# A change to a kernel

A Trainium2 kernel in Tile for eight cores. Each change is traced through the code before it is run; then its result is given, and at the end why.

## The inputs

From the reference program:

~~~python
kernel_name = 'mk_perceiver_d1_seqx_r8_e1b402'
~~~

The reference program's inputs, by name, type and shape, before any split over the cores:

~~~text
x: bfloat16 [4, 128, 128]
ctx_1024: bfloat16 [4, 2048, 128]
fside_BxSxS2_0: bfloat16 [4, 128, 2048]
mask_Bx1x1xS2_ff0: bfloat16 [4, 1, 1, 2048]
L0_xattn_Wq: bfloat16 [4, 128, 16, 64]
L0_xattn_Wk: bfloat16 [4, 128, 16, 64]
L0_xattn_Wv: bfloat16 [4, 128, 16, 64]
L0_xattn_Wo: bfloat16 [4, 16, 64, 128]
L0_xattn_Wth: bfloat16 [4, 1, 32]
L0_xattn_bth: bfloat16 [4, 32]
L0_xattn_Wto: bfloat16 [4, 32, 1]
L0_xattn_bto: bfloat16 [4, 1]
L0_xattn_Wf1: bfloat16 [4, 128, 512]
L0_xattn_bf1: bfloat16 [4, 512]
L0_xattn_Wf2: bfloat16 [4, 512, 128]
L0_xattn_bf2: bfloat16 [4, 128]
L0_attn_Wq: bfloat16 [16, 128, 8]
L0_attn_bq: bfloat16 [16, 8]
L0_attn_Wk: bfloat16 [16, 128, 8]
L0_attn_bk: bfloat16 [16, 8]
L0_attn_Wv: bfloat16 [16, 128, 8]
L0_attn_bv: bfloat16 [16, 8]
L0_attn_Wo: bfloat16 [128, 128]
L0_attn_bo: bfloat16 [128]
L0_ffn_gate_w: bfloat16 [8, 128]
L0_ffn_w1: bfloat16 [8, 128, 512]
L0_ffn_b1: bfloat16 [8, 512]
L0_ffn_w2: bfloat16 [8, 512, 128]
L0_ffn_b2: bfloat16 [8, 128]
~~~

## The kernel

This version passes the check below.

~~~python
import concourse.bass as bass
from concourse import mybir
BF = mybir.dt.bfloat16
F32 = mybir.dt.float32
HF = mybir.dt.float16
I32 = mybir.dt.int32
AF = mybir.ActivationFunctionType
ALU = mybir.AluOpType
AX = mybir.AxisListType
L = 4
NT = 16
G = 2
def input_shard_spec():
    b = ("core_a", "core_b")
    h = ("core_a", "core_b", "hbm")
    return {
        "x": (b, "hbm", None),
        "ctx_1024": (b, None, None),
        "fside_BxSxS2_0": (b, "hbm", None),
        "mask_Bx1x1xS2_ff0": (b, None, None, None),
        "L0_xattn_Wq": (None, None, h, None),
        "L0_xattn_Wk": (None, None, h, None),
        "L0_xattn_Wv": (None, None, h, None),
        "L0_xattn_Wo": (None, h, None, None),
    }
def bc(ap, axis, n):
    a = ap.unsqueeze(axis)
    shape = list(a.shape)
    shape[axis] = n
    return a.to_broadcast(shape)
def kernel(tc, ins, outs):
    nc = tc.nc
    V, S, P, T = nc.vector, nc.scalar, nc.gpsimd, nc.tensor
    out = outs[0]
    ins = {k: v[tuple(slice(None) for _ in v.shape)] for k, v in ins.items()}
    out = out[:, :, :]
    from contextlib import ExitStack
    with ExitStack() as es:
        const = es.enter_context(tc.sbuf_pool(name="const", bufs=1))
        wk = es.enter_context(tc.sbuf_pool(name="wk", bufs=2))
        psS = es.enter_context(tc.psum_pool(name="psS", bufs=2))
        psA = es.enter_context(tc.psum_pool(name="psA", bufs=1))
        psM = es.enter_context(tc.psum_pool(name="psM", bufs=2))
        R_BF1, R_MASK, R_BF2 = 12, 28, 44
        R_BQ, R_BK, R_B1, R_GW, R_BO = 0, 1, 2, 34, 42
        xin = const.tile([128, 128], BF, name="xin")
        rows = const.tile([128, 128], BF, name="rows")
        rows2 = const.tile([128, 128], BF, name="rows2")
        V.memset(rows[:], 0.0)
        V.memset(xin[:], 0.0)
        dbc = const.tile([128, G, 4, 8, 512], BF, name="dbc")
        fs = ins["fside_BxSxS2_0"]
        fnat = wk.tile([128, 2048], BF, tag="mk", name="fnat", bufs=3)
        V.memset(fnat[64:128, :], 0.0)
        def load_dbc(g, ch, n):
            for j in range(4):
                r = 32 * g + 8 * j
                nc.sync.dma_start(
                    out=dbc[32 * j:32 * j + 32, g, ch, 0:n, :],
                    in_=bc(fs[0, r:r + n, 512 * ch:512 * ch + 512], 0, 32))
        for i, n in enumerate(("L0_xattn_Wth", "L0_xattn_bth", "L0_xattn_Wto")):
            src = ins[n].flatten().rearrange("(l k) -> l k", l=4)
            nc.sync.dma_start(out=rows[4 * i:4 * i + 4, :].rearrange("l (j k) -> l j k", j=4),
                              in_=bc(src, 1, 4))
        nc.sync.dma_start(out=fnat[0:64, :], in_=fs[0, :, :])
        S.dma_start(out=rows[R_BF1:R_BF1 + 16, :],
                    in_=ins["L0_xattn_bf1"].flatten().rearrange("(r c) -> r c", c=128))
        S.dma_start(out=rows[R_BF2:R_BF2 + 4, :], in_=ins["L0_xattn_bf2"][:, :])
        S.dma_start(out=xin[0:64, :], in_=ins["x"][0, :, :])
        hw = wk.tile([128, 4, L, 128], BF, tag="mkp", name="hw", bufs=2)
        for i, n in enumerate(("L0_xattn_Wq", "L0_xattn_Wk", "L0_xattn_Wv")):
            nc.sync.dma_start(out=hw[:, i], in_=ins[n].rearrange("l d n h -> d l (n h)"))
        nc.sync.dma_start(out=hw[:, 3], in_=ins["L0_xattn_Wo"].rearrange("l n h d -> (n h) l d"))
        mkb = const.tile([128, NT], BF, name="mkb")
        P.dma_start(out=mkb[:].rearrange("p (c i) -> p c i", i=4),
                    in_=ins["mask_Bx1x1xS2_ff0"].flatten().rearrange("(c p i) -> p c i", p=128, i=4))
        bto = const.tile([128, L], BF, name="bto")
        P.dma_start(out=bto[:], in_=bc(ins["L0_xattn_bto"].flatten(), 0, 128))
        for ch in range(4):
            load_dbc(0, ch, 4)
        ctxn = const.tile([128, NT, 128], BF, name="ctxn")
        nc.sync.dma_start(out=ctxn[:].rearrange("p (c i) d -> p c i d", i=4), in_=ins["ctx_1024"][0].rearrange("(c p i) d -> p c i d", p=128, i=4))
        wf1 = const.tile([128, L, 512], BF, name="wf1")
        wf2 = const.tile([128, L, 4, 128], BF, name="wf2")
        def load_ffn(l):
            nc.sync.dma_start(out=wf1[:, l], in_=ins["L0_xattn_Wf1"][l])
            nc.sync.dma_start(out=wf2[:, l], in_=ins["L0_xattn_Wf2"][l].rearrange("(c p) d -> p c d", p=128))
        load_dbc(1, 0, 4)
        load_dbc(1, 1, 4)
        load_ffn(0)
        load_dbc(1, 2, 4)
        load_dbc(1, 3, 4)
        for l in range(1, L):
            load_ffn(l)
        aw = const.tile([128, 3, 16, 8], BF, name="aw")
        for i, n in enumerate(("L0_attn_Wq", "L0_attn_Wk", "L0_attn_Wv")):
            nc.sync.dma_start(out=aw[:, i], in_=ins[n].rearrange("h d k -> d h k"))
        awo = const.tile([128, 128], BF, name="awo")
        nc.sync.dma_start(out=awo[:], in_=ins["L0_attn_Wo"][:, :])
        abv = const.tile([128, 128], BF, name="abv")
        nc.sync.dma_start(out=abv[:], in_=bc(ins["L0_attn_bv"].flatten(), 0, 128))
        eb2 = const.tile([128, 128], BF, name="eb2")
        P.memset(eb2[:], 0.0)
        P.memset(rows2[:], 0.0)
        nc.sync.dma_start(out=eb2[0:8, :], in_=ins["L0_ffn_b2"][:, :])
        nc.sync.dma_start(out=rows2[R_BQ:R_BQ + 1, :], in_=ins["L0_attn_bq"].flatten().unsqueeze(0))
        nc.sync.dma_start(out=rows2[R_BK:R_BK + 1, :], in_=ins["L0_attn_bk"].flatten().unsqueeze(0))
        nc.sync.dma_start(out=rows2[R_BO:R_BO + 1, :], in_=ins["L0_attn_bo"].flatten().unsqueeze(0))
        nc.sync.dma_start(out=rows2[R_B1:R_B1 + 32, :], in_=ins["L0_ffn_b1"].flatten().rearrange("(r c) -> r c", c=128))
        nc.sync.dma_start(out=rows2[R_GW:R_GW + 8, :], in_=ins["L0_ffn_gate_w"][:, :])
        ones = const.tile([128, 128], F32, name="ones")
        V.memset(ones[:], 1.0)
        idf = const.tile([128, 128], F32, name="idf")
        P.affine_select(out=idf[:], in_=ones[:], pattern=[[-1, 128]], compare_op=ALU.is_equal,
                        fill=0.0, base=0, channel_multiplier=1)
        idb = const.tile([128, 128], BF, name="idb")
        V.tensor_copy(idb[:], idf[:])
        idh = const.tile([128, 128], HF, name="idh")
        V.tensor_copy(idh[:], idf[:])
        blk4 = const.tile([128, 4], F32, name="blk4")
        V.tensor_reduce(out=blk4[:], in_=idf[:].rearrange("p (j k) -> p j k", j=4), axis=AX.X, op=ALU.add)
        hm = const.tile([128, 8], BF, name="hm")
        hmt = const.tile([128, 16], F32, name="hmt")
        V.tensor_reduce(out=hmt[:], in_=idf[:].rearrange("p (j k) -> p j k", j=16), axis=AX.X, op=ALU.add)
        V.tensor_add(out=hm[:], in0=hmt[:, 0:8], in1=hmt[:, 8:16])
        selI = const.tile([128, 64], HF, name="selI")
        V.tensor_add(out=selI[:], in0=idf[:, 0:64], in1=idf[:, 64:128])
        half = const.tile([128, 2], F32, name="half")
        V.memset(half[:, 0:1], 0.5)
        V.memset(half[:, 1:2], -0.5)
        mean = const.tile([128, 128], F32, name="mean")
        V.memset(mean[:], 1.0 / 128)
        cen = const.tile([128, 128], F32, name="cen")
        V.tensor_sub(out=cen[:], in0=idf[:], in1=mean[:])
        def misc(shape, dt):
            return psM.tile(shape, dt, tag="misc", name="misc")
        pc = const.tile([128, 128], F32, name="pc")
        t_ = misc([128, 128], BF)
        T.transpose(t_[:], rows[:], idb[:])
        V.tensor_copy(pc[:], t_[:])
        def small(shape, name):
            return const.tile(shape, F32, name=name)
        w_, b_, c_ = pc[:, 0:4], pc[:, 4:8], pc[:, 8:12]
        rw = small([128, L], "rw")
        V.reciprocal(rw[:], w_)
        tau = small([128, L], "tau")
        V.scalar_tensor_tensor(out=tau[:], in0=b_, scalar=-1.0, in1=rw[:], op0=ALU.mult, op1=ALU.mult)
        V.tensor_scalar(out=tau[:], in0=tau[:], scalar1=3.0e38, scalar2=-3.0e38, op0=ALU.min, op1=ALU.max)
        gt = small([128, L], "gt")
        V.tensor_scalar(out=gt[:], in0=w_, scalar1=0.0, scalar2=None, op0=ALU.is_gt)
        lt = small([128, L], "lt")
        V.tensor_scalar(out=lt[:], in0=w_, scalar1=0.0, scalar2=None, op0=ALU.is_lt)
        sg = small([128, L], "sg")
        V.tensor_sub(out=sg[:], in0=gt[:], in1=lt[:])
        cf = small([128, 2, L], "cf")
        V.tensor_mul(out=cf[:], in0=pc[:, 0:8].rearrange("p (a l) -> p a l", a=2), in1=bc(c_, 1, 2))
        vals = small([128, 2, L], "vals")
        V.tensor_mul(out=vals[:], in0=cf[:], in1=bc(lt[:], 1, 2))
        zb = small([128, L], "zb")
        V.tensor_scalar(out=zb[:], in0=w_, scalar1=0.0, scalar2=None, op0=ALU.is_equal)
        V.tensor_mul(out=zb[:], in0=zb[:], in1=c_)
        rb = small([128, L], "rb")
        V.tensor_scalar_max(rb[:], b_, 0.0)
        V.tensor_mul(out=zb[:], in0=zb[:], in1=rb[:])
        V.tensor_add(out=vals[:, 1], in0=vals[:, 1], in1=zb[:])
        V.tensor_mul(out=cf[:], in0=cf[:], in1=bc(sg[:], 1, 2))
        chi = const.tile([128, 2, L], BF, name="chi")
        V.tensor_copy(chi[:], cf[:])
        clo = small([128, 2, L], "clo")
        V.tensor_sub(out=clo[:], in0=cf[:], in1=chi[:])
        coef = const.tile([128, L, 4, 4], BF, name="coef")
        for a in range(2):
            V.tensor_tensor(out=coef[:, :, 2 * a, :], in0=bc(chi[:, a, :], 2, 4), in1=bc(blk4[:], 1, L), op=ALU.mult)
            V.tensor_tensor(out=coef[:, :, 2 * a + 1, :], in0=bc(clo[:, a, :], 2, 4), in1=bc(blk4[:], 1, L), op=ALU.mult)
        quart = const.tile([128, 128], BF, name="quart")
        V.memset(quart[:], 0.25)
        vh = const.tile([128, 2, 8], BF, name="vh")
        V.tensor_copy(vh[:, 0], vals[:].rearrange("p a l -> p (a l)"))
        V.tensor_sub(out=vh[:, 1], in0=vals[:].rearrange("p a l -> p (a l)"), in1=vh[:, 0])
        off_ = misc([128, 8], F32)
        for a in range(2):
            T.matmul(off_[:], lhsT=quart[:], rhs=vh[:, a], start=(a == 0), stop=(a == 1))
        offs = small([128, 2, L], "offs")
        V.tensor_copy(offs[:], off_[:].rearrange("p (a l) -> p a l", a=2))
        V.tensor_add(out=offs[:, 1], in0=offs[:, 1], in1=bto[:])
        fw = const.tile([128, L, 8, 2, 2, 128], HF, name="fw")
        hT3 = wk.tile([128, L, 3, 128], BF, tag="mkp", name="hT3", bufs=2)
        fm2 = [wk.tile([128, 2, 2, 2, 128], HF, tag="hs", name="fm") for l in range(2)]
        fm = [fm2[l // 2][:, l % 2] for l in range(L)]
        def fuse(l):
            t_ = misc([128, 3, 128], BF)
            for i in range(3):
                T.transpose(t_[:, i], hw[:, i, l], idb[:])
            S.copy(hT3[:, l], t_[:])
            for a in range(2):
                t_ = misc([128, 2, 128], F32)
                r = slice(64 * a, 64 * a + 64)
                T.matmul(t_[:, 0], lhsT=hT3[r, l, 0], rhs=hT3[r, l, 1], start=True, stop=True)
                T.matmul(t_[:, 1], lhsT=hT3[r, l, 2], rhs=hw[r, 3, l], start=True, stop=True)
                S.mul(fm[l][:, 0, a], t_[:, 0], 0.125)
                S.copy(fm[l][:, 1, a], t_[:, 1])
        def gather(layers):
            fwr = [fw[:, l].rearrange("p r a h c -> p r (a h c)") for l in layers]
            with tc.collective(replica_groups=[list(range(8))], shared_outs=fwr, sems=len(layers)) as cc:
                for i, l in enumerate(layers):
                    cc.remote_dma_broadcast_einops(fwr[i], fm[l].rearrange("p a h c -> p (a h c)"),
                                                   remote_sem=cc.sems[i], repeat="R p f -> S p R f")
                for i, l in enumerate(layers):
                    cc.wait_inc(cc.sems[i], 16, acquire=[fwr[i]])
        fuse(0)
        gather([0])
        def spread(g, eng):
            bsel = wk.tile([128, 4, 4, 32], BF, tag="E", name="bsel", bufs=8)
            V.tensor_copy(bsel[:], bc(idf[:, 32 * g:32 * g + 32].rearrange("p (j o q) -> p o q j", o=2, q=4)[:, 1], 3, 32))
            for ch in range(4):
                for f_ in range(4, 8):
                    t_ = psS.tile([128, 512], F32, tag="sp", name="bd")
                    T.matmul(t_[:], lhsT=bsel[:, f_ - 4].rearrange("p j k -> p (j k)"), rhs=fnat[:, 512 * ch:512 * ch + 512],
                             start=True, stop=True)
                    eng[f_ % 2](dbc[:, g, ch, f_, :], t_[:])
        spread(0, (V.tensor_copy, S.copy))
        dT = const.tile([128, NT, 64], BF, name="dT")
        for i in range(0, NT, 8):
            t_ = misc([128, 8, 128], BF)
            for k in range(8):
                c_ = 512 * ((i + k) // 4) + (i + k) % 4
                T.transpose(t_[:, k, :], fnat[:, c_:c_ + 509:4], idb[:])
            V.tensor_copy(dT[:, i:i + 8, :], t_[:, :, 0:64])
        ctxT = const.tile([128, NT, 128], BF, name="ctxT")
        ctxa = const.tile([128, NT, 130], BF, name="ctxa")
        em = const.tile([128, NT], F32, name="em")
        def prep_ctx():
            for i in range(0, NT, 8):
                t_ = misc([128, 8, 128], BF)
                for k in range(8):
                    T.transpose(t_[:, k, :], ctxn[:, i + k, :], idb[:])
                (V.tensor_copy if i else S.copy)(ctxT[:, i:i + 8, :], t_[:])
            S.activation(em[:], mkb[:], AF.Exp)
            P.tensor_tensor(out=ctxa[:, :, 0:128], in0=ctxn[:], in1=bc(em[:], 2, 128), op=ALU.mult)
            V.tensor_copy(ctxa[:, :, 128], em[:])
        xT = const.tile([128, 64], F32, name="xT")
        t_ = misc([128, 128], BF)
        T.transpose(t_[:], xin[:], idb[:])
        V.tensor_copy(xT[:], t_[:, 0:64])
        bf1b = const.tile([128, 16], BF, name="bf1b")
        V.tensor_copy(bf1b[:], pc[:, R_BF1:R_BF1 + 16])
        nb1 = const.tile([128, 16], F32, name="nb1")
        V.tensor_scalar_mul(nb1[:], pc[:, R_BF1:R_BF1 + 16], -1.0)
        c2 = const.tile([128, L], F32, name="c2")
        def prep_c2(l):
            t_ = misc([128, 1], F32)
            for c in range(4):
                T.matmul(t_[:], lhsT=wf2[:, l, c], rhs=bf1b[:, 4 * l + c:4 * l + c + 1], start=(c == 0), stop=(c == 3))
            V.tensor_add(out=c2[:, l:l + 1], in0=t_[:], in1=pc[:, R_BF2 + l:R_BF2 + l + 1])
        xfin = const.tile([128, 64], F32, name="xfin")
        rcp = const.tile([128, L, G, 4], F32, name="rcp")
        okm = const.tile([128, 80], F32, name="okm")
        mcols = mkb[:]
        V.tensor_scalar(out=okm[:, 32:48], in0=mcols, scalar1=-20.0, scalar2=None, op0=ALU.is_ge)
        V.scalar_tensor_tensor(out=okm[:, 48:64], in0=mcols, scalar=20.0, in1=okm[:, 32:48], op0=ALU.is_le, op1=ALU.mult)
        V.scalar_tensor_tensor(out=okm[:, 32:48], in0=mcols, scalar=-1000.0, in1=okm[:, 48:64], op0=ALU.is_le, op1=ALU.add)
        mneg = const.tile([128, L], F32, name="mneg")
        def bias_f(l, g, done):
            for ch in range(4):
                ps = psA.tile([128, 4, 4, 4, 8], F32, tag="mlp", name="mlp", bufs=2)
                for hh in range(2):
                    src = dbc[:, g, ch, 4 * hh:4 * hh + 4, :]
                    mk = wk.tile([128, 4, 512], BF, tag="mk", name="mk", bufs=3)
                    V.tensor_scalar(out=mk[:], in0=src, scalar1=tau[:, l:l + 1], scalar2=None, op0=ALU.is_gt)
                    for fp in range(4):
                        for i in range(4):
                            T.matmul(ps[:, i, :, :, 4 * hh + fp], lhsT=mk[:, fp, i:512:4],
                                     rhs=coef[:, l], start=True, stop=True)
                    yield
                psv = ps[:].rearrange("p i c j f -> p c i (j f)")
                lo = wk.tile([128, 2, 4, 32], F32, tag="lo", name="lo", bufs=2)
                for a in range(2):
                    S.activation(lo[:, a], psv[:, 2 * a + 1], AF.Identity, bias=offs[:, a, l:l + 1])
                ab = wk.tile([128, 2, 4, 32], F32, tag="ab", name="ab", bufs=3)
                V.tensor_tensor(out=ab[:], in0=lo[:], in1=psv[:, 0:4:2], op=ALU.add)
                P.tensor_mul(out=ab[:, 0], in0=ab[:, 0], in1=dT[:, 4 * ch:4 * ch + 4, 32 * g:32 * g + 32])
                first = g == 0 and ch == 0
                f = wk.tile([128, 4, 32], F32, tag="f", name="f", bufs=3)
                if first:
                    mx = wk.tile([128, 1], F32, tag="mx", name="mx")
                    V.tensor_tensor_reduce(out=f[:], in0=ab[:, 0], in1=ab[:, 1], op0=ALU.add, op1=ALU.max,
                                           scale=1.0, scalar=-3.0e38, accum_out=mx[:])
                    mt = misc([128, 128], F32)
                    T.transpose(mt[:], bc(mx[:, 0], 1, 128), idf[:])
                    V.tensor_reduce(out=mneg[:, l:l + 1], in_=mt[:], axis=AX.X, op=ALU.max, negate=True)
                else:
                    P.tensor_tensor(out=f[:], in0=ab[:, 0], in1=ab[:, 1], op=ALU.add)
                done(ch, f)
                yield
        def bias_block(l, g, E):
            def done(ch, f):
                S.activation(E[:, 4 * ch:4 * ch + 4, :], f[:], AF.Exp, bias=mneg[:, l:l + 1])
            yield from bias_f(l, g, done)
        sqp = [const.tile([128, 128], F32, name=f"sqp{i}") for i in range(3)]
        for t in sqp:
            P.memset(t[:], 0.0)
        def norm(x, kind, slot, *dsts):
            n = x.shape[-1]
            pp = misc([128, 256], F32)
            T.matmul(pp[:, 0:n], lhsT=cen[:], rhs=x, start=True, stop=True)
            sq = sqp[slot]
            S.activation(sq[:, 0:n], pp[:, 0:n], AF.Square)
            T.matmul(pp[:, 64:65], lhsT=sq[:], rhs=mean[:, 0:1], start=True, stop=True)
            xc = wk.tile([128, 64], F32, tag="xc", name="xc", bufs=3)
            S.copy(xc[:, 0:n], pp[:, 0:n])
            nr = wk.tile([128, 2], F32, tag="nr", name="nr", bufs=3)
            v, r = nr[:, 0:1], nr[:, 1:2]
            V.tensor_scalar_add(v, pp[:, 64:65], 1e-5 if kind == "ln" else 0.0)
            P.tensor_tensor(out=r, in0=v, in1=half[:, 1:2] if kind == "ln" else half[:, 0:1], op=ALU.pow)
            if kind == "n":
                V.tensor_scalar_add(r, r, 1e-6)
                V.reciprocal(r, r)
            dg = wk.tile([128, 64], F32, tag="dg", name="dg", bufs=3)
            V.tensor_scalar_mul(dg[:, 0:n], idf[:, 0:n], r)
            T.matmul(pp[:, 128:128 + n], lhsT=ones[:], rhs=dg[:, 0:n], start=True, stop=True)
            for d in dsts:
                V.tensor_tensor(out=d, in0=pp[:, 128:128 + n], in1=xc[:, 0:n], op=ALU.mult)
        def head(l, k, h):
            return fw[:, l, h // 2, k, h % 2]
        def queries(l, g, x):
            xn = wk.tile([128, 32], HF, tag=f"xn{g}", name="xn")
            norm(x, "n", g, xn[:])
            qq = misc([128, 16, 32], F32)
            for h in range(16):
                T.matmul(qq[:, h], lhsT=head(l, 0, h), rhs=xn[:], start=True, stop=True)
            qs = wk.tile([128, 512], HF, tag=f"qs{g}", name="qs")
            S.copy(qs[:], qq[:].rearrange("p h f -> p (h f)"))
            return qs
        def pv_step(pv, pt, i, t):
            for b in range(4):
                T.matmul(pv[:, b // 2, (b % 2) * 129:(b % 2) * 129 + 129], lhsT=pt[:, i, b * 128:(b + 1) * 128],
                         rhs=ctxa[:, t, 0:129], start=(t == 0 and b % 2 == 0), stop=(t == NT - 1 and b % 2 == 1),
                         skip_group_check=True)
        def attend(l, g, qs, E, pv):
            for tp in range(NT // 2):
                es_ = wk.tile([128, 2, 512], HF, tag="es", name="es", bufs=3)
                for i in range(2):
                    t = 2 * tp + i
                    sp = psS.tile([128, 512], F32, tag="sp", name="sp")
                    T.matmul(sp[:], lhsT=ctxT[:, t, :], rhs=qs[:], start=True, stop=True)
                    S.activation(es_[:, i, :], sp[:], AF.Exp)
                pt = wk.tile([128, 2, 512], HF, tag="pt", name="pt", bufs=3)
                V.tensor_tensor(out=pt[:].rearrange("p i (h f) -> p i h f", f=32),
                                in0=es_[:].rearrange("p i (h f) -> p i h f", f=32),
                                in1=bc(E[:, 2 * tp:2 * tp + 2, :], 2, 16), op=ALU.mult)
                for i in range(2):
                    pv_step(pv, pt, i, 2 * tp + i)
                yield
        def post(l, g, pv, x, rc):
            pvv = pv[:, :, 0:258].rearrange("p a (b c) -> p a b c", b=2)
            V.reciprocal(rc.rearrange("p (a b) -> p a b", a=2), pvv[:, :, :, 128])
            un = wk.tile([128, 4, 128], HF, tag="un", name="un")
            V.tensor_tensor(out=un[:].rearrange("p (a b) c -> p a b c", a=2), in0=pvv[:, :, :, 0:128],
                            in1=bc(rc.rearrange("p (a b) -> p a b", a=2), 3, 128), op=ALU.mult)
            ut = misc([128, 4, 128], HF)
            for b in range(4):
                T.transpose(ut[:, b, :], un[:, b, :], idh[:])
            uT = wk.tile([128, 512], HF, tag="uT", name="uT")
            S.copy(uT[:], ut[:].rearrange("p b c -> p (b c)"))
            yp = misc([128, 32], F32)
            for h in range(16):
                T.matmul(yp[:], lhsT=head(l, 1, h), rhs=uT[:, 32 * h:32 * h + 32], start=(h == 0), stop=(h == 15))
            x1 = wk.tile([128, 32], F32, tag=f"x{g}", name="x1", bufs=3)
            V.tensor_add(out=x1[:], in0=x, in1=yp[:])
            xn = wk.tile([128, 32], HF, tag=f"xn{g}", name="xn")
            norm(x1[:], "n", g, xn[:])
            hp = misc([128, 4, 32], F32)
            for c in range(4):
                T.matmul(hp[:, c, :], lhsT=wf1[:, l, c * 128:(c + 1) * 128], rhs=xn[:], start=True, stop=True)
            hT = wk.tile([128, 4, 32], HF, tag=f"hT{g}", name="hT")
            V.tensor_tensor(out=hT[:], in0=hp[:], in1=bc(nb1[:, 4 * l:4 * l + 4], 2, 32), op=ALU.max)
            yp = misc([128, 32], F32)
            for c in range(4):
                T.matmul(yp[:], lhsT=wf2[:, l, c], rhs=hT[:, c], start=(c == 0), stop=(c == 3))
            if l == L - 1:
                x2 = xfin[:, 32 * g:32 * g + 32]
            else:
                x2 = wk.tile([128, 32], F32, tag=f"x{g}", name="x2", bufs=3)[:]
            V.scalar_tensor_tensor(out=x2, in0=yp[:], scalar=c2[:, l:l + 1], in1=x1[:], op0=ALU.add, op1=ALU.add)
            return x2
        x0 = const.tile([128, 64], F32, name="x0")
        norm(xT[:], "ln", 2, x0[:])
        Es = [[wk.tile([128, NT, 32], BF, tag="E", name="E", bufs=8) for g in range(G)] for l in range(L)]
        for l in range(1, L):
            fuse(l)
        gather([1, 2, 3])
        prep_ctx()
        for _ in bias_block(0, 0, Es[0][0]):
            pass
        xs = [x0[:, 32 * g:32 * g + 32] for g in range(G)]
        qs = [queries(0, g, xs[g]) for g in range(G)]
        spread(1, (S.copy, V.tensor_copy))
        blocks = [(l, g) for l in range(L) for g in range(G)]
        def fills():
            for l, g in blocks[1:]:
                yield from bias_block(l, g, Es[l][g])
        fill = fills()
        for n, (l, g) in enumerate(blocks):
            pv = psA.tile([128, 2, 512], F32, tag="pv", name="pv")
            for k, _ in enumerate(attend(l, g, qs[g], Es[l][g], pv)):
                for _ in range(2 if n == 0 or k < 4 else 1):
                    next(fill, None)
            if g == 0:
                prep_c2(l)
            xs[g] = post(l, g, pv, xs[g], rcp[:, l, g])
            if l + 1 < L:
                qs[g] = queries(l + 1, g, xs[g])
        for _ in fill:
            pass
        ew1, ew2 = [], []
        for i in range(2):
            t = wk.tile([128, 4, 512], BF, tag="mk", name="ew1", bufs=3)
            nc.sync.dma_start(out=t[:], in_=ins["L0_ffn_w1"][4 * i:4 * i + 4].rearrange("e d f -> d e f"))
            ew1.append(t)
        for i in range(2):
            t = wk.tile([128, 4, 4, 128], BF, tag="mkp", name="ew2", bufs=2)
            for q in range(4):
                nc.sync.dma_start(out=t[:, q], in_=ins["L0_ffn_w2"][4 * i + q].rearrange("(c p) d -> p c d", p=128))
            ew2.append(t)
        mT = const.tile([128, 64], HF, name="mT")
        x1 = const.tile([128, 64], F32, name="x1f")
        norm(xfin[:], "n", 2, x1[:])
        V.tensor_add(out=x1[:], in0=x1[:], in1=xT[:])
        norm(x1[:], "ln", 2, mT[:])
        every = const.tile([128, 8, 64], HF, name="every")
        with tc.collective(replica_groups=[list(range(8))], shared_outs=[every[:]], sems=1) as cc:
            (recv,) = cc.sems
            cc.remote_dma_broadcast_einops(every[:], mT[:], remote_sem=recv, repeat="R p f -> S p R f")
            cc.wait_inc(recv, 16, acquire=[every[:]])
        pid = nc.partition_id()
        pc2 = const.tile([128, 128], F32, name="pc2")
        t_ = misc([128, 128], BF)
        T.transpose(t_[:], rows2[:], idb[:])
        V.tensor_copy(pc2[:], t_[:])
        cmw = const.tile([128, 192], F32, name="cmw")
        P.memset(cmw[:], 0.0)
        for hg in range(2):
            P.affine_select(out=cmw[64 * hg:64 * hg + 64, :], in_=cmw[64 * hg:64 * hg + 64, :], pattern=[[-1, 192]],
                            compare_op=ALU.is_ge, fill=-1e9, base=64, channel_multiplier=1)
        cm = const.tile([128, 128], BF, name="cm")
        V.tensor_copy(cm[:], cmw[:, bass.ds((1 - pid % 2) * 64, 128)])
        QS = const.tile([128, 2, 64], HF, name="QS")
        P.memset(QS[:], 0.0)
        C = const.tile([128, 2, 8, 8], HF, name="C")
        P.memset(C[:], 0.0)
        VV = const.tile([128, 8, 17], HF, name="VV")
        P.memset(VV[:], 1.0)
        xa = const.tile([128, 64], F32, name="xa")
        V.tensor_scalar_add(xa[:], x1[:], pc2[:, R_BO:R_BO + 1])
        awf = aw[:].rearrange("p a h k -> p a (h k)")
        qp = misc([128, 64], F32)
        T.matmul(qp[:], lhsT=awf[:, 0, :], rhs=mT[:], start=True, stop=True)
        isq = float(1.0 / (8.0 ** 0.5))
        for hg in range(2):
            ps_ = slice(64 * hg, 64 * hg + 64)
            V.tensor_scalar(out=QS[ps_, hg, :], in0=qp[ps_, :], scalar1=pc2[ps_, R_BQ:R_BQ + 1], scalar2=isq,
                            op0=ALU.add, op1=ALU.mult)
        kv = const.tile([128, 2, 64], HF, name="kv")
        V.tensor_copy(kv[:], every[:, bass.ds((pid // 2) * 2, 2), :])
        kvf = kv[:].rearrange("p a b -> p (a b)")
        kp = misc([128, 128], F32)
        T.matmul(kp[:], lhsT=awf[:, 1, :], rhs=kvf, start=True, stop=True)
        vp = misc([128, 128], F32)
        T.matmul(vp[:], lhsT=kvf, rhs=awf[:, 2, :], start=True, stop=True)
        kT = const.tile([128, 128], HF, name="kT")
        V.tensor_scalar_add(kT[:], kp[:], pc2[:, R_BK:R_BK + 1])
        KM = const.tile([128, 8, 128], HF, name="KM")
        V.tensor_tensor(out=KM[:], in0=bc(kT[:], 1, 8), in1=bc(hm[:], 2, 128), op=ALU.mult)
        V.tensor_tensor(out=VV[:, :, 0:16].rearrange("p h (g k) -> p g h k", g=2),
                        in0=vp[:].rearrange("p (g h k) -> p g h k", g=2, h=8),
                        in1=abv[:].rearrange("p (g h k) -> p g h k", g=2, h=8), op=ALU.add)
        sc = psA.tile([128, 2, 512], F32, tag="pv", name="sc")
        for a in range(2):
            T.matmul(sc[:, a], lhsT=QS[:].rearrange("p a b -> p (a b)"), rhs=KM[:, 4 * a:4 * a + 4, :].rearrange("p h k -> p (h k)"),
                     start=True, stop=False)
            T.matmul(sc[:, a].rearrange("p (h k) -> p h k", h=4), lhsT=idb[:], rhs=bc(cm[:], 1, 4), start=False, stop=True)
        scv = sc[:].rearrange("p a (h k) -> p (a h) k", h=4)
        nm = const.tile([128, 8], F32, name="nm")
        V.tensor_reduce(out=nm[:], in_=scv, axis=AX.X, op=ALU.max)
        sd = wk.tile([128, 8, 128], F32, tag="mk", name="sd", bufs=3)
        V.tensor_tensor(out=sd[:], in0=scv, in1=bc(nm[:], 2, 128), op=ALU.subtract)
        pr = wk.tile([128, 8, 128], HF, tag="es", name="pr", bufs=3)
        S.activation(pr[:], sd[:], AF.Exp)
        pT_ = misc([128, 8, 128], HF)
        for h in range(8):
            T.transpose(pT_[:, h, :], pr[:, h, :], idh[:])
        pT = wk.tile([128, 8, 128], HF, tag="pt", name="pT", bufs=3)
        V.tensor_copy(pT[:, 0:4], pT_[:, 0:4])
        S.copy(pT[:, 4:8], pT_[:, 4:8])
        ov = misc([128, 8, 17], F32)
        for h in range(8):
            T.matmul(ov[:, h, :], lhsT=pT[:, h, :], rhs=VV[:, h, :], start=True, stop=True)
        rcs = const.tile([128, 8], F32, name="rcs")
        V.reciprocal(rcs[:], ov[:, :, 16])
        for hg in range(2):
            ps_ = slice(64 * hg, 64 * hg + 64)
            V.tensor_tensor(out=C[ps_, hg], in0=ov[ps_, :, 8 * hg:8 * hg + 8], in1=bc(rcs[ps_, :], 2, 8), op=ALU.mult)
        cT = misc([128, 64], F32)
        T.matmul(cT[:], lhsT=C[:].rearrange("p a h k -> p (a h k)"), rhs=selI[:], start=True, stop=True)
        cTs = const.tile([128, 64], HF, name="cTs")
        V.tensor_copy(cTs[:], cT[:])
        ap_ = misc([128, 64], F32)
        T.matmul(ap_[:], lhsT=awo[:], rhs=cTs[:], start=True, stop=True)
        x2 = const.tile([128, 64], F32, name="x2f")
        V.tensor_add(out=x2[:], in0=xa[:], in1=ap_[:])
        xmb = const.tile([128, 64], HF, name="xmb")
        xmT = const.tile([128, 128], F32, name="xmT")
        P.memset(xmT[:], 0.0)
        norm(x2[:], "ln", 2, xmb[:], xmT[:, 0:64])
        x2r = const.tile([64, 128], F32, name="x2r")
        t_ = misc([64, 128], F32)
        T.transpose(t_[:], x2[:], idf[:])
        S.copy(x2r[:], t_[:])
        gp = misc([128, 8], F32)
        T.matmul(gp[:], lhsT=xmT[:], rhs=pc2[:, R_GW:R_GW + 8], start=True, stop=True)
        gl = const.tile([64, 8], F32, name="gl")
        V.tensor_copy(gl[:], gp[0:64, :])
        g8 = const.tile([64, 8], F32, name="g8")
        V.max(out=g8[:], in_=gl[:])
        g2 = const.tile([64, 8], F32, name="g2")
        P.memset(g2[:], -3.0e38)
        V.tensor_copy(g2[:, 0:2], g8[:, 0:2])
        gr = const.tile([64, 8], F32, name="gr")
        V.match_replace(out=gr[:], in_to_replace=g2[:], in_values=gl[:], imm_value=-3.2e38)
        ge = const.tile([64, 8], F32, name="ge")
        ng = const.tile([64, 1], F32, name="ng")
        V.tensor_scalar_mul(ng[:], g8[:, 0:1], -1.0)
        gs = const.tile([64, 1], F32, name="gs")
        S.activation(ge[:], gl[:], AF.Exp, bias=ng[:], accum_out=gs[:])
        V.reciprocal(gs[:], gs[:])
        sel = const.tile([64, 8], F32, name="sel")
        V.tensor_tensor(out=sel[:], in0=gr[:], in1=gl[:], op=ALU.not_equal)
        cw = const.tile([128, 128], F32, name="cw")
        P.memset(cw[:], 0.0)
        V.scalar_tensor_tensor(out=cw[0:64, 0:8], in0=ge[:], scalar=gs[:], in1=sel[:], op0=ALU.mult, op1=ALU.mult)
        cwh = const.tile([64, 8], F32, name="cwh")
        V.tensor_scalar_mul(cwh[:], cw[0:64, 0:8], 0.5)
        ct = misc([128, 128], F32)
        T.transpose(ct[:], cw[:], idf[:])
        cwT = const.tile([128, 128], BF, name="cwT")
        V.tensor_copy(cwT[:], ct[:])
        bp = misc([128, 128], F32)
        T.matmul(bp[:], lhsT=cwT[:], rhs=eb2[:], start=True, stop=True)
        acc = wk.tile([64, 128], F32, tag="acc", name="acc")
        V.tensor_add(out=acc[:], in0=x2r[:], in1=bp[0:64, :])
        for e2 in range(4):
            hp = psS.tile([128, 8, 64], F32, tag="sp", name="hp")
            for k in range(8):
                e, c = 2 * e2 + k // 4, k % 4
                T.matmul(hp[:, k, :], lhsT=ew1[e // 4][:, e % 4, c * 128:(c + 1) * 128], rhs=xmb[:], start=True, stop=True)
            hb = wk.tile([128, 8, 64], F32, tag="es", name="hb2", bufs=3)
            V.tensor_tensor(out=hb[:], in0=hp[:], in1=bc(pc2[:, R_B1 + 8 * e2:R_B1 + 8 * e2 + 8], 2, 64), op=ALU.add)
            th = wk.tile([128, 8, 64], F32, tag="pt", name="th", bufs=3)
            S.activation(th[:], hb[:], AF.Tanh, scale=0.5)
            hs = wk.tile([128, 8, 128], HF, tag="hs", name="hs")
            P.memset(hs[:, :, 64:128], 0.0)
            V.scalar_tensor_tensor(out=hs[:, :, 0:64], in0=th[:], scalar=1.0, in1=hb[:], op0=ALU.add, op1=ALU.mult)
            for q in range(2):
                e = 2 * e2 + q
                yp = misc([128, 128], F32)
                for c in range(4):
                    T.matmul(yp[:], lhsT=hs[:, 4 * q + c, :], rhs=ew2[e // 4][:, e % 4, c, :], start=(c == 0), stop=(c == 3))
                a2 = wk.tile([64, 128], BF if e == 7 else F32, tag="accf" if e == 7 else "acc", name="acc2")
                V.scalar_tensor_tensor(out=a2[:], in0=yp[0:64, :], scalar=cwh[:, e:e + 1], in1=acc[:], op0=ALU.mult, op1=ALU.add)
                acc = a2
        ev2 = const.tile([64, 8, 128], BF, name="ev2")
        with tc.collective(replica_groups=[list(range(8))], shared_outs=[ev2[:]], sems=1) as cc:
            (recv,) = cc.sems
            cc.remote_dma_broadcast_einops(ev2[:], acc[:], remote_sem=recv, repeat="R p f -> S p R f")
            cc.wait_inc(recv, 16, acquire=[ev2[:]])
        nc.sync.dma_start(out=out.rearrange("b s d -> (b s) d").rearrange("(r p) f -> p r f", r=8), in_=ev2[:])
~~~

## The check

Each version is built for the chip and then run in the instruction-level simulator with its race detector on. The run must end, and the outputs must be finite and agree with the reference within bounds. A version can fail by a data race, a semaphore race, a deadlock, NaN or inf, wrong values, a read of memory that it has not written, or a refusal by the build. The simulator fills memory that was never written with NaN and refuses most reads of bytes that still belong to an earlier tile. Tile gives a tile its slot at its first write; tiles of one tag take their slots in the order in which the code first writes them, while other ready work may be reordered; a deadlock over slots is found when the kernel is built.

## Change 1, to the kernel above

~~~diff
--- before.py
+++ after.py
@@ -260,7 +260,7 @@
         V.scalar_tensor_tensor(out=okm[:, 48:64], in0=mcols, scalar=20.0, in1=okm[:, 32:48], op0=ALU.is_le, op1=ALU.mult)
         V.scalar_tensor_tensor(out=okm[:, 32:48], in0=mcols, scalar=-1000.0, in1=okm[:, 48:64], op0=ALU.is_le, op1=ALU.add)
         mneg = const.tile([128, L], F32, name="mneg")
-        def bias_f(l, g, done):
+        def bias_f(l, g, done, shift=True):
             for ch in range(4):
                 ps = psA.tile([128, 4, 4, 4, 8], F32, tag="mlp", name="mlp", bufs=2)
                 for hh in range(2):
@@ -279,7 +279,7 @@
                 ab = wk.tile([128, 2, 4, 32], F32, tag="ab", name="ab", bufs=3)
                 V.tensor_tensor(out=ab[:], in0=lo[:], in1=psv[:, 0:4:2], op=ALU.add)
                 P.tensor_mul(out=ab[:, 0], in0=ab[:, 0], in1=dT[:, 4 * ch:4 * ch + 4, 32 * g:32 * g + 32])
-                first = g == 0 and ch == 0
+                first = shift and g == 0 and ch == 0
                 f = wk.tile([128, 4, 32], F32, tag="f", name="f", bufs=3)
                 if first:
                     mx = wk.tile([128, 1], F32, tag="mx", name="mx")
@@ -413,25 +413,15 @@
         for _ in fill:
             pass
         ew1, ew2 = [], []
-        for i in range(2):
-            t = wk.tile([128, 4, 512], BF, tag="mk", name="ew1", bufs=3)
-            nc.sync.dma_start(out=t[:], in_=ins["L0_ffn_w1"][4 * i:4 * i + 4].rearrange("e d f -> d e f"))
+        for e in range(8):
+            t = wk.tile([128, 512], BF, tag="E", name="ew1", bufs=8)
+            nc.sync.dma_start(out=t[:], in_=ins["L0_ffn_w1"][e])
             ew1.append(t)
         for i in range(2):
             t = wk.tile([128, 4, 4, 128], BF, tag="mkp", name="ew2", bufs=2)
             for q in range(4):
                 nc.sync.dma_start(out=t[:, q], in_=ins["L0_ffn_w2"][4 * i + q].rearrange("(c p) d -> p c d", p=128))
             ew2.append(t)
-        mT = const.tile([128, 64], HF, name="mT")
-        x1 = const.tile([128, 64], F32, name="x1f")
-        norm(xfin[:], "n", 2, x1[:])
-        V.tensor_add(out=x1[:], in0=x1[:], in1=xT[:])
-        norm(x1[:], "ln", 2, mT[:])
-        every = const.tile([128, 8, 64], HF, name="every")
-        with tc.collective(replica_groups=[list(range(8))], shared_outs=[every[:]], sems=1) as cc:
-            (recv,) = cc.sems
-            cc.remote_dma_broadcast_einops(every[:], mT[:], remote_sem=recv, repeat="R p f -> S p R f")
-            cc.wait_inc(recv, 16, acquire=[every[:]])
         pid = nc.partition_id()
         pc2 = const.tile([128, 128], F32, name="pc2")
         t_ = misc([128, 128], BF)
@@ -450,6 +440,70 @@
         P.memset(C[:], 0.0)
         VV = const.tile([128, 8, 17], HF, name="VV")
         P.memset(VV[:], 1.0)
+        rcf = rcp[:].rearrange("p l g b -> p (l g b)")
+        V.tensor_scalar(out=okm[:, 48:80], in0=rcf, scalar1=10.0, scalar2=None, op0=ALU.is_le)
+        V.scalar_tensor_tensor(out=okm[:, 0:32], in0=rcf, scalar=1e-30, in1=okm[:, 48:80], op0=ALU.is_ge, op1=ALU.mult)
+        cnt = const.tile([128, 1], F32, name="cnt")
+        V.tensor_reduce(out=cnt[:], in_=okm[:, 0:48], axis=AX.X, op=ALU.add)
+        t_ = misc([128, 1], F32)
+        T.matmul(t_[:], lhsT=ones[:], rhs=cnt[:], start=True, stop=True)
+        flag = const.tile([128, 1], I32, name="flag")
+        V.tensor_scalar(out=flag[:], in0=t_[:], scalar1=128.0 * 48 - 0.5, scalar2=None, op0=ALU.is_lt)
+        def careful():
+            V.tensor_copy(ctxa[:, :, 0:128], ctxn[:])
+            V.memset(ctxa[:, :, 128:129], 1.0)
+            xx = [x0[:, 32 * g:32 * g + 32] for g in range(G)]
+            rc2 = const.tile([128, 4], F32, name="rc2")
+            for l, g in blocks:
+                q = queries(l, g, xx[g])
+                F = wk.tile([128, NT, 32], F32, tag="es", name="F", bufs=3)
+                def done(ch, f):
+                    V.tensor_tensor(out=F[:, 4 * ch:4 * ch + 4, :], in0=f[:], in1=bc(mkb[:, 4 * ch:4 * ch + 4], 2, 32), op=ALU.add)
+                for _ in bias_f(l, g, done, False):
+                    pass
+                def logits(t, dst):
+                    sp = psS.tile([128, 512], F32, tag="sp", name="sp")
+                    T.matmul(sp[:], lhsT=ctxT[:, t, :], rhs=q[:], start=True, stop=True)
+                    V.tensor_tensor(out=dst[:].rearrange("p (h f) -> p h f", f=32), in0=sp[:].rearrange("p (h f) -> p h f", f=32),
+                                    in1=bc(F[:, t, :], 1, 16), op=ALU.add)
+                m = wk.tile([128, 512], F32, tag="pt", name="m", bufs=3)
+                logits(0, m)
+                for t in range(1, NT):
+                    z = wk.tile([128, 512], F32, tag="es", name="z", bufs=3)
+                    logits(t, z)
+                    V.tensor_max(m[:], m[:], z[:])
+                mt = misc([128, 4, 128], F32)
+                for b in range(4):
+                    T.transpose(mt[:, b], m[:, 128 * b:128 * b + 128], idf[:])
+                mc = wk.tile([128, 4], F32, tag="mx", name="mc")
+                V.tensor_reduce(out=mc[:], in_=mt[:], axis=AX.X, op=ALU.max)
+                mt = misc([128, 4, 128], F32)
+                for b in range(4):
+                    T.transpose(mt[:, b], bc(mc[:, b], 1, 128), idf[:])
+                mr = wk.tile([128, 512], F32, tag="pt", name="mr", bufs=3)
+                V.tensor_copy(mr[:], mt[:].rearrange("p b c -> p (b c)"))
+                pv = psA.tile([128, 2, 512], F32, tag="pv", name="pv")
+                for t in range(NT):
+                    z = wk.tile([128, 512], F32, tag="es", name="z", bufs=3)
+                    logits(t, z)
+                    V.tensor_sub(out=z[:], in0=z[:], in1=mr[:])
+                    pt = wk.tile([128, 1, 512], HF, tag="pt", name="pt", bufs=3)
+                    S.activation(pt[:, 0], z[:], AF.Exp)
+                    pv_step(pv, pt, 0, t)
+                xx[g] = post(l, g, pv, xx[g], rc2[:])
+        bad = nc.values_load(flag[0:1, 0:1], min_val=0, max_val=1)
+        with tc.If(bad > 0):
+            careful()
+        mT = const.tile([128, 64], HF, name="mT")
+        x1 = const.tile([128, 64], F32, name="x1f")
+        norm(xfin[:], "n", 2, x1[:])
+        V.tensor_add(out=x1[:], in0=x1[:], in1=xT[:])
+        norm(x1[:], "ln", 2, mT[:])
+        every = const.tile([128, 8, 64], HF, name="every")
+        with tc.collective(replica_groups=[list(range(8))], shared_outs=[every[:]], sems=1) as cc:
+            (recv,) = cc.sems
+            cc.remote_dma_broadcast_einops(every[:], mT[:], remote_sem=recv, repeat="R p f -> S p R f")
+            cc.wait_inc(recv, 16, acquire=[every[:]])
         xa = const.tile([128, 64], F32, name="xa")
         V.tensor_scalar_add(xa[:], x1[:], pc2[:, R_BO:R_BO + 1])
         awf = aw[:].rearrange("p a h k -> p a (h k)")
@@ -552,7 +606,7 @@
             hp = psS.tile([128, 8, 64], F32, tag="sp", name="hp")
             for k in range(8):
                 e, c = 2 * e2 + k // 4, k % 4
-                T.matmul(hp[:, k, :], lhsT=ew1[e // 4][:, e % 4, c * 128:(c + 1) * 128], rhs=xmb[:], start=True, stop=True)
+                T.matmul(hp[:, k, :], lhsT=ew1[e][:, c * 128:(c + 1) * 128], rhs=xmb[:], start=True, stop=True)
             hb = wk.tile([128, 8, 64], F32, tag="es", name="hb2", bufs=3)
             V.tensor_tensor(out=hb[:], in0=hp[:], in1=bc(pc2[:, R_B1 + 8 * e2:R_B1 + 8 * e2 + 8], 2, 64), op=ALU.add)
             th = wk.tile([128, 8, 64], F32, tag="pt", name="th", bufs=3)
~~~

### Trace

1. The hunks, in order.
 - `bias_f` gains `shift=True`, and `first` becomes `shift and g == 0 and ch == 0`.
 - `ew1` changes from two `[128, 4, 512]` tiles of tag `mk` to eight `[128, 512]` tiles of tag `E`.
 - The final `norm` calls, `mT`, `x1` and the `every` collective move down.
 - After the `VV` memset come a check (`rcf`, `okm`, `cnt`, `flag`), the function `careful`, and `values_load` with `tc.If`. `careful` uses tags `es`, `pt`, `mx`, `mk`, `lo`, `ab`, `f`, `sp`, `misc`, `pv` and `mlp`.
 - The expert matmul reads `ew1[e]`.

2. `shift`. `bias_block` still calls `bias_f(l, g, done)`, so the main path keeps its max. With False, every chunk takes the `P.tensor_tensor` line, which reads SBUF only. `mneg` is then neither written nor needed, because the new `done` does not read it.

3. Tag `E` has 8 slots. `bsel` is 4·4·32·2 = 1024 B, `E` is 16·32·2 = 1024 B and `ew1` is 512·2 = 1024 B, so the slots do not grow. The order of first writes is bsel, E(0,0), bsel, E(0,1) … E(3,1), then eight `ew1`. Can an `ew1` wait for ever? Its slot comes from an `Es` tile, last read in the `V.tensor_tensor` of `attend`. The last one, E(3,1), is freed when block 7 attends, which needs no `ew1`. `careful` takes no `E` tile, so holding all eight to the end blocks nothing.

4. Tag `mk` with 3 slots. `careful` calls `bias_f`, which writes `mk` tiles. Had `ew1` stayed there, two of three slots would be held across the branch; now none is. `sd` (8·128·4 = 4096 B) comes afterwards and fits the 4096 B slot. `mkp` still holds two `ew2` tiles, and `careful` calls no `fuse`, so nothing else asks for it.

5. Expert indices. For e2 = 0, k = 0: e = 0, c = 0, `ew1[0][:, 0:128]`. For k = 7: e = 1, c = 3, columns 384:512. For e2 = 3, k = 7: e = 7. The load `ins["L0_ffn_w1"][e]` is d by f, `[128, 512]`, the same slice as before.

6. The check. Is any of `okm[:, 0:48]` unwritten? `okm[:, 32:48]` was set earlier from the mask. `rcf` is 4·2·4 = 32 columns; `okm[:, 48:80]` is 32 columns inside the 80, and the next line writes `okm[:, 0:32]`. The earlier use of columns 48:64 ended in the older `V` line, and Tile tracks the overwrite. `rcp` is filled for all eight (l, g) by `V.reciprocal(rc...)`, four columns on 128 partitions each. All 48 columns are written.

7. The flag. `cnt` is at most 48 per partition. The `ones` matmul sums 128 of them to 6144 on every partition, in fp32 small integers. 6144 < 6143.5 is false, giving 0; one failed entry gives 6143, hence 1. `flag` is int32 in SBUF and the PSUM source is one operand of a `V` instruction, which is legal. The load carries `min_val=0, max_val=1`, matching the two values. The internals of `values_load` are not printed.

8. Moved reads. `xa` reads `x1` and `qp` reads `mT`; both stay after the moved block. `kv` reads `every` after `cc.wait_inc(recv, 16, ...)`, also later in the code. The section left ahead of the branch (`pc2`, `cm`, the memsets) uses `rows2`, `cmw` and `pid`, none of which needs `mT`. No wait is lost with the move, and `careful` holds no collective, so cores that take different branches still meet in `every`.

9. Slots in `careful`, tag `es`, 3 slots of 2048 B. `F` is 16·32·4 = 2048 B and lives through the block; `z` is 2048 B. Does the third `z` need the slot of `F`? The allocator takes a slot from the free pool: F holds one, z(1) and z(2) the others, and z(3) takes the one z(1) released after `V.tensor_max`. The same holds at z(15) and in the second loop. The next block's `F` waits for earlier `z` tiles or the old `F`, all finished by then. No cycle.

10. Tag `pt`, 3 slots. `m` is held until its four transposes; `mr` takes a second slot and stays; the 16 `pt` tiles of 1024 B use the remaining two. `mx` has two slots, and `mc` is 16 B. `x0`/`x1` tags have three slots: the old x2, x1 and the new x2 just fit, and in the last layer x2 is `xfin`.

11. PSUM in `careful`. `mt` is 4·128·4 = 2048 B, one bank of `misc`. `pv` has one buffer, freed by `post` before the next block writes it. `pv_step(pv, pt, 0, t)` indexes `pt[:, 0, ...]`, which exists. At t = 0 the b = 0 and b = 2 matmuls start their banks; b = 1 and b = 3 find clear bits on disjoint columns and overwrite, the idiom the Trainium skill allows on its PSUM page.

12. Arithmetic if the branch is taken. `mt` after the first transposes has query-head columns on partitions, so `mc` is the max over the 128 context rows, `m` having covered the 16 tiles. The broadcast transposes give mr[i, 128b+j] = mc[j, b]. `F` carries f plus mask, `ctxa` is reset to plain context with a ones column, so the softmax is not masked twice. `rc2[:]` is `[128, 4]` and rearranges like `rcp[:, l, g]`. The result lands in `xfin`.

13. If it is not taken, does anything later read memory that only the branch writes? `rc2` is used only inside. `xfin` is fully written by the main loop; `ctxa` is not read afterwards. Later `es`, `pt` and `sp` tiles are written before their reads.

14. Space. The new constants are `cnt`, `flag` and `rc2`, 24 B of payload; other tags keep their maxima except `mx`, which grows to 16 B. That growth is small.

15. Weighing. No unordered access and no unwritten byte was found. The riskiest new access is the `es` ring with `F` held, closed by free-pool slots and the release of each `z` after its last read. What remains open is the builder's treatment of the branch and of `values_load`, which the lines do not show. The forecast is that the version passes.

Verdict before the run: it passes the check (chance of passing: 83 in 100).

### Result

The version passed the check.

## Why change 1 passed

A near version deadlocked:

~~~text
concourse.bass_interp.DeadlockException: Deadlock detected!
Tile hs_8570 (needed by I-8571, InstMemset from kernel.py::615) is waiting for a slot of tag 'hs' (without tag= or offset=, a tile's tag is its name) of pool 'wk' (bufs=2); all of that tag's slots are held by hs_8510, hs_8540.
Tile mk_3994 (needed by I-3953, BassTileConditionalBlock from kernel.py::495) is waiting for a slot of tag 'mk' (without tag= or offset=, a tile's tag is its name) of pool 'wk' (bufs=3); only 2 of that tag's slots are held (by ew1_3890, ew1_3892), but this control-flow block can't start until as many are free as its body uses.
[cut]
~~~

From that version to this one:

~~~diff
--- before.py
+++ after.py
@@ -414,7 +414,7 @@
             pass
         ew1, ew2 = [], []
-        for i in range(2):
-            t = wk.tile([128, 4, 512], BF, tag="mk", name="ew1", bufs=3)
-            nc.sync.dma_start(out=t[:], in_=ins["L0_ffn_w1"][4 * i:4 * i + 4].rearrange("e d f -> d e f"))
+        for e in range(8):
+            t = wk.tile([128, 512], BF, tag="E", name="ew1", bufs=8)
+            nc.sync.dma_start(out=t[:], in_=ins["L0_ffn_w1"][e])
             ew1.append(t)
         for i in range(2):
@@ -607,5 +607,5 @@
             for k in range(8):
                 e, c = 2 * e2 + k // 4, k % 4
-                T.matmul(hp[:, k, :], lhsT=ew1[e // 4][:, e % 4, c * 128:(c + 1) * 128], rhs=xmb[:], start=True, stop=True)
+                T.matmul(hp[:, k, :], lhsT=ew1[e][:, c * 128:(c + 1) * 128], rhs=xmb[:], start=True, stop=True)
             hb = wk.tile([128, 8, 64], F32, tag="es", name="hb2", bufs=3)
             V.tensor_tensor(out=hb[:], in0=hp[:], in1=bc(pc2[:, R_B1 + 8 * e2:R_B1 + 8 * e2 + 8], 2, 64), op=ALU.add)
~~~

The place most likely to break is the slot count of tag `mk` at `tc.If(bad > 0)`. `careful()` calls `bias_f`, whose `mk = wk.tile([128, 4, 512], BF, tag="mk", name="mk", bufs=3)` draws on the 3 slots of that tag. The expert weights are loaded ahead of the branch and last read in the `hp` matmuls after it.

The near version put them in `tag="mk"`. Its message says that `ew1_3890` and `ew1_3892` held 2 slots while the `BassTileConditionalBlock` was waiting, because the block "can't start until as many are free as its body uses". One was free, so the body evidently uses more. The two `ew1` tiles are released only by matmuls after the block, and those need the block's result: a cycle. The message states this rule; no skill page does. The `hs` line of the message is likely a consequence: the matmuls that release the two held `hs` tiles need values computed from `hp`, and `hp` needs `xmb`, which is computed after the block.

In this version `t = wk.tile([128, 512], BF, tag="E", name="ew1", bufs=8)` keeps the weights in a tag that the branch body never uses, so all 3 `mk` slots come free before the block. The build found the near version's deadlock, so no program of it reaches a chip.

The trace in hindsight. Step 4 decided it: with `ew1` left in `mk`, "two of three slots would be held across the branch; now none is". It named the right tag and holder but not the rule as the message puts it, that the block can't start until as many slots of the tag are free as its body uses; step 9 looked only at how slots are drawn inside the arm.

Step 10's "the remaining two" is right: `m` is released by its transposes, which precede the `pt` writes, so only `mr` then holds one of the 3 slots.

Step 1's list of tags is incomplete: through `queries`, `post` and `norm`, `careful` also writes tiles of the `xn`, `qs`, `x` and `hT` tags and of `un`, `uT`, `xc`, `nr` and `dg`. Step 15's doubt about the branch is settled for the build and simulator; whether a run took `careful()` is not shown. Steps 7 and 15 rested on the unprinted `values_load`.

To carry over. When a `tc.If` body is added to a Tile kernel, list the tags its body writes and check that no tile written before the block and read after it holds slots of those tags that the block needs free to start.
